# Spectral convolution of 64-channel images with linear and residual terms

A Trainium2 kernel in raw Bass, and a series of changes to it. Each change is traced through the code, then its result is given.

For each of 16 images the sync engine loads tiles of `x` into eight ring slots, and the tensor engine takes the height transform into `bank[0]` and `bank[1]`, transposes it through `hrow` into `hcol`, and takes the width transform into `bank[6]`, which the scalar engine copies into `modes`. A middle phase transposes the complex kernel rows, mixes channels per mode, splits each result into three bf16 parts in `ypart` and spreads them into `spec`, whose bytes held `hrow` and `hcol` before. The last phase walks 64 units per image: `copy_six` feeds `copies`, `inverse_w` undoes the width transform group by group, `rest` and `row_part` build `bst`, and `sum_unit` adds the height inverse to the `w_lin` product before `add_x` adds the input. Each engine runs its own instruction stream, and counting semaphores order them; on the tensor engine matmuls and transposes start and complete in program order.

## The reference

~~~python
import numpy as np
import jax
import jax.numpy as jnp
def _softmax(x, axis=-1):
    return jax.nn.softmax(x, axis=axis)
def _gelu(x):
    return jax.nn.gelu(x, approximate=True)
def _silu(x):
    return jax.nn.silu(x)
def _sigmoid(x):
    return jax.nn.sigmoid(x)
def _layernorm(x, axis=-1, eps=1e-5):
    m = jnp.mean(x, axis=axis, keepdims=True)
    v = jnp.var(x, axis=axis, keepdims=True)
    return (x - m) / jnp.sqrt(v + eps)
def _scatter_add(tgt, idx, src, axis=0):
    return tgt.at[idx].add(src)
def _segment_sum(src, seg, n):
    return jax.ops.segment_sum(src, seg, n)
kernel_name = 'mk_conv_seq_d1_conv_nhwc64_cd6556'
def setup_inputs(seed: int = 0):
    np.random.seed(seed)
    _w = jnp.asarray
    def _rec_inputs():
        import jax
        import jax.numpy as jnp
        _gk = jax.random.key(seed)
        x = -7.109e-05 + 0.9999 * jax.random.normal(jax.random.fold_in(_gk, 1), (16, 256, 256, 64), jnp.float32)
        return x
    x = _rec_inputs()
    def _L0_conv_setup():
        import jax, jax.numpy as jnp
        import numpy as np
        B, H, W, C = (16, 256, 256, 64)
        M1, M2 = (20, 20)
        key = jax.random.key(seed)
        k1, k2, k3, k4 = jax.random.split(key, 4)
        std = 5.0 / 3.0 * np.sqrt(2.0 / (C + C))
        points = jax.random.normal(k1, (B, H, W, C), dtype=jnp.float32)
        kernel_real = std * jax.random.normal(k2, (M1, M2, C, C), dtype=jnp.float32)
        kernel_imag = std * jax.random.normal(k3, (M1, M2, C, C), dtype=jnp.float32)
        w_lin = jax.random.normal(k4, (C, C), dtype=jnp.float32) / np.sqrt(C)
        return {'points': points, 'kernel_real': kernel_real, 'kernel_imag': kernel_imag, 'w_lin': w_lin}
    _L0_conv_all = _L0_conv_setup()
    _L0_conv_in = {k: v for k, v in _L0_conv_all.items() if k in ('kernel_real', 'kernel_imag', 'w_lin', )}
    del _L0_conv_all
    return {
        "x": x,
        "L0_conv_kernel_real": _L0_conv_in["kernel_real"],
        "L0_conv_kernel_imag": _L0_conv_in["kernel_imag"],
        "L0_conv_w_lin": _L0_conv_in["w_lin"],
    }
def reference(x, L0_conv_kernel_real, L0_conv_kernel_imag, L0_conv_w_lin):
    import jax
    import jax.numpy as jnp
    def _L0_conv_ref(points, kernel_real, kernel_imag, w_lin):
        import jax, jax.numpy as jnp
        import numpy as np
        B, H, W, C = (16, 256, 256, 64)
        M1, M2 = (20, 20)
        kernel = kernel_real + 1j * kernel_imag
        fft = jnp.fft.rfftn(points, axes=(1, 2))
        idx1 = jnp.concatenate([jnp.arange(H - M1 // 2, H), jnp.arange(0, M1 // 2)])
        modes = fft[:, idx1, :M2, :]
        modes = jnp.einsum('xyij,bxyj->bxyi', kernel, modes)
        Wr = W // 2 + 1
        spec = jnp.zeros((B, H, Wr, C), dtype=fft.dtype)
        spec = spec.at[:, idx1, :M2, :].set(modes)
        ifft = jnp.fft.irfftn(spec, s=(H, W), axes=(1, 2))
        return ifft + points @ w_lin.T + points
    def _gn(v, G=32, eps=1e-5):
        B_, H_, W_, C_ = v.shape
        g = v.reshape(B_, H_, W_, G, C_ // G)
        m = jnp.mean(g, axis=(1, 2, 4), keepdims=True)
        s = jnp.var(g, axis=(1, 2, 4), keepdims=True)
        return ((g - m) / jnp.sqrt(s + eps)).reshape(v.shape)
    def _ln_c(v, eps=1e-6):
        m = jnp.mean(v, axis=-1, keepdims=True)
        s = jnp.var(v, axis=-1, keepdims=True)
        return (v - m) / jnp.sqrt(s + eps)
    def _ln_t(v, eps=1e-5):
        m = jnp.mean(v, axis=-1, keepdims=True)
        s = jnp.var(v, axis=-1, keepdims=True)
        return (v - m) / jnp.sqrt(s + eps)
    def _to_tokens(v):
        B_, H_, W_, C_ = v.shape
        return v.reshape(B_, H_ * W_, C_)
    def _from_tokens(t, like):
        return t.reshape(like.shape)
    x = _L0_conv_ref(x, L0_conv_kernel_real, L0_conv_kernel_imag, L0_conv_w_lin)
    return x
_drawn_inputs = setup_inputs
def setup_inputs(seed=0):
    import zlib
    import numpy as np
    out = dict(_drawn_inputs(seed))
    spreads = {}
    factors = {}
    for name, (base, spread) in spreads.items():
        noise = np.random.default_rng([zlib.crc32(name.encode()), seed]).standard_normal(out[name].shape)
        drawn = base * np.exp(spread * noise) if base else spread * noise
        out[name] = jnp.asarray(drawn.astype(out[name].dtype))
    for name, factor in factors.items():
        out[name] = (out[name] * factor).astype(out[name].dtype)
    return out
~~~

## The kernel

This version passes the check below.

~~~python
from contextlib import ExitStack
import concourse.bass as bass
from concourse import mybir
F32 = mybir.dt.float32
BF16 = mybir.dt.bfloat16
ALU = mybir.AluOpType
P = 128
H = W = 256
C = 64
KX = 20
KP = 11
ROWS = 2 * KP - 1
MODES_Y = 20
TILE_W = 32
TILE = TILE_W * C
SLOTS = 8
TILES = 2 * W // TILE_W
UNIT = 512
UNITS = TILES * TILE // UNIT
GROUPS = 16
BROWS = 6 * ROWS
SROWS = 3 * 2 * KX
YCOLS = 4 * 2 * KX
def wait(eng, sem, value):
    if not (isinstance(value, int) and value <= 0):
        eng.wait_ge(sem, value)
def sub(base, offset, dims):
    return bass.AP(base.tensor, base.offset + offset, [list(base.ap[0])] + dims)
def spectral_conv(nc, x, k_re, k_im, w_lin, t_h, t_w, t_id, t_sel, t_iw, t_ih, t_part, out):
    NB = x.shape[0]
    BH = NB // 2
    RB = NB * YCOLS
    SB = 2 * C * ROWS
    with ExitStack() as ctx:
        def sb(name, shape, dt):
            return ctx.enter_context(nc.sbuf_tensor(name, shape, dt))
        def sem(name):
            return ctx.enter_context(nc.semaphore(name))
        bank = [ctx.enter_context(nc.psum_tensor(f"bank{i}", [P, UNIT], F32)) for i in range(8)]
        dft_h = sb("dft_h", [P, 2, 32], F32)
        dft_w = sb("dft_w", [P, 2, 4, 2 * KX], F32)
        ident = sb("ident", [P, P], F32)
        sel = sb("sel", [P, C], BF16)
        inv_w = sb("inv_w", [SROWS, 2, W], BF16)
        inv_h = sb("inv_h", [BROWS, 2, P], BF16)
        part = sb("part", [BROWS, 2], F32)
        zero = sb("zero", [P, C], F32)
        w_nat = sb("w_nat", [P, P], F32)
        w_blk = sb("w_blk", [P, P], F32)
        ring = sb("ring", [P, SLOTS * TILE], F32)
        KN = MODES_Y * C * C // P
        kbuf = [ring[:, q * 3 * KN:(q + 1) * 3 * KN] for q in range(2)]
        at = 6 * KN
        lbuf = [ring[:, at + q * 4 * KN:at + (q + 1) * 4 * KN] for q in range(2)]
        at += 8 * KN
        ypart = ring[:, at:at + RB].bitcast(BF16)
        at += RB
        ysum = ring[:, at:at + 2 * KX * NB]
        at += 2 * KX * NB
        yrest = ring[:, at:at + 2 * KX * NB]
        at += 2 * KX * NB
        yminus = ring[:, at:at + KX * NB]
        assert at + KX * NB <= SLOTS * TILE
        half_buf = sb("half_buf", [P, 2 * P * C], BF16)
        bst = [half_buf[0:BROWS, h * P * C:(h + 1) * P * C] for h in range(2)]
        modes = half_buf[:, 0:2 * 2 * KP * KX * NB].bitcast(F32)
        spec = sb("spec", [P, max(16, NB) * SB], BF16)
        hrow = spec[:, 0:2 * 16 * W].bitcast(F32)
        hcol = spec[:, 2 * 16 * W:2 * 16 * W + 4 * ROWS * C].bitcast(F32)
        xt = sb("xt", [P, 2, UNIT], F32)
        copies = sb("copies", [SROWS, 2, 8 * BROWS], BF16)
        b1 = sb("b1", [BROWS, 2, UNIT], BF16)
        brest = sb("brest", [BROWS, 2, UNIT], F32)
        b2 = sb("b2", [BROWS, 2, UNIT], BF16)
        tables_in = sem("tables_in")
        cast_in = sem("cast_in")
        w_zeroed = sem("w_zeroed")
        w_turned = sem("w_turned")
        w_ready = sem("w_ready")
        x_in = [sem(f"x_in{s}") for s in range(SLOTS)]
        h_done = sem("h_done")
        h_evac = sem("h_evac")
        turn_done = sem("turn_done")
        turn_act = sem("turn_act")
        turn_dve = sem("turn_dve")
        w_done = sem("w_done")
        modes_in = sem("modes_in")
        k_in = [sem(f"k_in{q}") for q in range(2)]
        k_neg = sem("k_neg")
        kt_group = sem("kt_group")
        kt_act = sem("kt_act")
        kt_dve = sem("kt_dve")
        mix_done = sem("mix_done")
        yminus_in = sem("yminus_in")
        ysum_in = sem("ysum_in")
        y1_in = sem("y1_in")
        yrest_in = sem("yrest_in")
        y2_in = sem("y2_in")
        y3_in = sem("y3_in")
        zeroed = sem("zeroed")
        s_done = sem("s_done")
        s_act = sem("s_act")
        s_dve = sem("s_dve")
        xt_done = sem("xt_done")
        xt_in = sem("xt_in")
        unit_done = sem("unit_done")
        added = sem("added")
        stored = [sem(f"stored{s}") for s in range(SLOTS)]
        copies_in = sem("copies_in")
        iw_done = sem("iw_done")
        b1_in = sem("b1_in")
        brest_in = sem("brest_in")
        b2_in = sem("b2_in")
        b_in = sem("b_in")
        def slot(s):
            return ring[:, s * TILE:(s + 1) * TILE]
        def x_tile(t, b, j):
            hh, wq = j % 2, j // 2
            return t[bass.ds(b, 1), hh * P:(hh + 1) * P, wq * TILE_W:(wq + 1) * TILE_W, :].rearrange(
                "b h w c -> h (b w c)")
        block = ctx.enter_context(nc.Block())
        @block.sync
        def _(sp):
            def load(b, j):
                sp.dma_start(slot(j % SLOTS), x_tile(x, b, j)).then_inc(x_in[j % SLOTS], 16)
            for dst, src in ((dft_h, t_h), (ident, t_id)):
                sp.dma_start(dst[:], src).then_inc(tables_in, 16)
            for j in range(SLOTS):
                load(0, j)
            for dst, src in ((dft_w, t_w), (part, t_part)):
                sp.dma_start(dst[:], src).then_inc(tables_in, 16)
            sp.wait_ge(w_zeroed, 1)
            for e in range(2):
                sp.dma_start(w_nat[e * C:(e + 1) * C, e * C:(e + 1) * C], w_lin).then_inc(tables_in, 16)
            def forward(b, last):
                for t in range(TILES // 2):
                    later = t + SLOTS // 2
                    if last and later >= TILES // 2:
                        break
                    sp.wait_ge(h_done, b * (TILES // 2) + t + 1)
                    for hh in range(2):
                        if later < TILES // 2:
                            load(b, 2 * later + hh)
                        else:
                            load(b + 1, 2 * (later - TILES // 2) + hh)
            with sp.Fori(0, NB - 1) as b:
                forward(b, False)
            forward(NB - 1, True)
            def kernels(q, row, order):
                for t, src in enumerate((k_im, k_re)):
                    flat = src[bass.ds(row, 1)].rearrange("x y i j -> (x y i) j").rearrange("(s p) j -> p s j", p=P)
                    dst = kbuf[q].rearrange("p (s t j) -> p s t j", t=3, j=C)[:, :, t, :]
                    sp.dma_start(dst, flat).then_inc(k_in[q], 16)
            sp.wait_ge(h_done, NB * (TILES // 2))
            kernels(0, 10, 0)
            kernels(1, 11, 1)
            sp.wait_ge(kt_group, 6)
            kernels(0, 9, 2)
            with sp.Fori(2, 10) as k:
                minus_k = sp.snap(k * -1 + 10)
                sp.wait_ge(kt_group, 6 * (2 * k - 2))
                kernels(1, 10 + k, 2 * k - 1)
                sp.wait_ge(kt_group, 6 * (2 * k - 1))
                kernels(0, minus_k, 2 * k)
            sp.wait_ge(kt_group, 6 * 18)
            kernels(1, 0, 19)
            sp.wait_ge(s_done, 8 * 10 + 4)
            for j in range(SLOTS):
                load(0, j)
            def inverse(b, first, last):
                for j in range(TILES):
                    sp.wait_ge(added, b * UNITS + 4 * (j + 1))
                    sp.dma_start(x_tile(out, b, j), slot(j % SLOTS)).then_inc(stored[j % SLOTS], 16)
                    if (first and j == 0) or (last and j + SLOTS - 1 >= TILES):
                        continue
                    before = (j - 1) % SLOTS
                    n = 2 * b + (j - 1) // SLOTS + 1
                    sp.wait_ge(stored[before], 16 * n)
                    j2 = j + SLOTS - 1
                    load(b if j2 < TILES else b + 1, j2 % TILES)
            inverse(0, True, False)
            with sp.Fori(1, NB - 1) as b:
                inverse(b, False, False)
            inverse(NB - 1, False, True)
            for s in range(SLOTS):
                sp.wait_ge(stored[s], 16 * 2 * NB)
        @block.gpsimd
        def _(pool):
            pool.memset(w_nat[:], 0.0).then_inc(w_zeroed, 1)
            for dst, src in ((sel, t_sel), (inv_w, t_iw), (inv_h, t_ih)):
                pool.dma_start(dst[:], src).then_inc(cast_in, 16)
            pool.wait_ge(h_done, NB * (TILES // 2))
            pool.memset(ypart, 0.0).then_inc(zeroed, 1)
            pool.memset(zero[:], 0.0).then_inc(zeroed, 1)
            pool.wait_ge(zeroed, 2)
            def negate(q, count):
                pool.wait_ge(k_in[q], 32 * count)
                of = kbuf[q].rearrange("p (s t j) -> p s t j", t=3, j=C)
                pool.tensor_tensor(of[:, :, 2, :], sub(zero[:], 0, [[0, 10], [1, C]]), of[:, :, 0, :],
                                   ALU.subtract).then_inc(k_neg, 1)
            negate(0, 1)
            negate(1, 1)
            negate(0, 2)
            with pool.Fori(2, 10) as k:
                negate(1, k)
                negate(0, k + 1)
            negate(1, 10)
        @block.tensor
        def _(pe):
            pe.wait_ge(tables_in, 6 * 16)
            pe.wait_ge(cast_in, 3 * 16)
            pe.transpose(bank[7][:, 0:P], w_nat[:], ident[:]).then_inc(w_turned, 1)
            def forward(b):
                for t in range(TILES // 2):
                    for hh in range(2):
                        s = 2 * (t % (SLOTS // 2)) + hh
                        pe.wait_ge(x_in[s], 16 * (2 * b + t // (SLOTS // 2) + 1))
                    if t > 1:
                        pe.wait_ge(h_evac, b * (TILES // 2) + t - 1)
                    for hh in range(2):
                        tile = slot(2 * (t % (SLOTS // 2)) + hh).rearrange("p (w c) -> p w c", c=C)
                        for g in range(4):
                            last = pe.matmul(bank[t % 2][32 * g:32 * g + 32, :], dft_h[:, hh, :],
                                             tile[:, :, 16 * g:16 * g + 16], start=hh == 0, stop=hh == 1,
                                             tile_position=(0, 32 * g))
                    last.then_inc(h_done, 1)
                pe.wait_ge(h_evac, (b + 1) * (TILES // 2))
                for j in range(8):
                    if j >= 4:
                        pe.wait_ge(turn_act if j % 2 else turn_dve, 4 * b + (j - 4) // 2 + 1)
                    wh = j // 4
                    for q in range(4):
                        c16 = 4 * (j % 4) + q
                        last = pe.transpose(bank[2 + j % 4][:, P * q:P * (q + 1)],
                                            hrow[:, c16 * W + wh * P:c16 * W + (wh + 1) * P], ident[:])
                    last.then_inc(turn_done, 1)
                pe.wait_ge(turn_act, 4 * (b + 1))
                pe.wait_ge(turn_dve, 4 * (b + 1))
                for k in range(KP):
                    rows = [(0, k)] + [(1, KP - 1 + k)] * (k > 0)
                    todo = [(wh, sc, m) for wh in range(2) for sc, m in rows]
                    for n, (wh, sc, m) in enumerate(todo):
                        for ri in range(2):
                            last = pe.matmul(bank[6][ri * C:(ri + 1) * C, 2 * KX * k:2 * KX * (k + 1)],
                                             hcol[:, (wh * ROWS + m) * C:(wh * ROWS + m + 1) * C],
                                             dft_w[:, wh, 2 * sc + ri, :],
                                             start=n == 0, stop=n == len(todo) - 1, tile_position=(0, ri * C))
                last.then_inc(w_done, 1)
                pe.wait_ge(modes_in, b + 1)
            with pe.Fori(0, NB) as b:
                forward(b)
            def turn_kernels(q, first=False):
                q, buf = q
                pe.wait_ge(k_neg, q + 1)
                for t in range(2):
                    for j in range(3):
                        if t == 0 and not first:
                            pe.wait_ge(kt_dve, 3 * q - 2 + j)
                        if t == 1:
                            pe.wait_ge(kt_act, 3 * q + j + 1)
                        for s in range(4 * j, min(4 * j + 4, 10)):
                            last = pe.transpose(bank[j][:, P * (s - 4 * j):P * (s - 4 * j + 1)],
                                                kbuf[buf][:, (3 * s + 1 - t) * C:(3 * s + 3 - t) * C], ident[:])
                        last.then_inc(kt_group, 1)
            def mix(q, k, minus):
                q, buf = q
                pe.wait_ge(kt_act, 3 * q + 3)
                pe.wait_ge(kt_dve, 3 * q + 3)
                if minus:
                    wait(pe, yminus_in, k - 1)
                else:
                    wait(pe, ysum_in, k)
                for kx in range(KX):
                    at = ((minus * KP + k) * KX + kx) * NB
                    last = pe.matmul(bank[3 + minus][:, kx * NB:(kx + 1) * NB],
                                     lbuf[buf][:, kx * P:(kx + 1) * P],
                                     modes[:, bass.ds(at, NB)], start=True, stop=True)
                last.then_inc(mix_done, 1)
            def spread(k):
                pe.wait_ge(y3_in, k + 1)
                pe.wait_ge(y1_in, k + 1)
                zero = isinstance(k, int) and k == 0
                for i in range(4 if zero else 8):
                    row, ps, bh = i // 4, i // 2 % 2, i % 2
                    wait(pe, s_dve if bh else s_act, i // 2 if zero else 4 * k - 2 + i // 2)
                    for b in range(BH):
                        o = row * RB + (bh * BH + b) * YCOLS + ps * 2 * KX
                        last = pe.matmul(bank[5 + bh][0:SROWS, b * C:(b + 1) * C], ypart[:, o:o + SROWS],
                                         sel[:], start=True, stop=True)
                    last.then_inc(s_done, 1)
            def step(k):
                turn_kernels((2 * k, 0))
                mix((2 * k - 1, 1), k, 0)
                spread(k - 1)
                turn_kernels((2 * k + 1, 1))
                mix((2 * k, 0), k, 1)
            turn_kernels((0, 0), first=True)
            turn_kernels((1, 1))
            mix((0, 0), 0, 0)
            step(1)
            with pe.Fori(2, 10) as k:
                step(k)
            mix((19, 1), 10, 1)
            spread(9)
            spread(10)
            def turn_x(U, u):
                if u % 4 == 0:
                    j = u // 4
                    n, s = U
                    pe.wait_ge(x_in[j % SLOTS], 16 * (2 * NB + 2 * n + j // SLOTS + 1))
                n, s = U
                wait(pe, xt_in, n * UNITS + u - 1)
                base = (u // 4) % SLOTS * TILE + (u % 4) * UNIT
                for q in range(4):
                    last = pe.transpose(bank[u % 2][:, P * q:P * (q + 1)],
                                        ring[:, base + P * q:base + P * (q + 1)], ident[:])
                last.then_inc(xt_done, 1)
            def inverse_w(b, half, v):
                n = (2 * b + half) * GROUPS + v
                wait(pe, brest_in, n - 1)
                pe.wait_ge(copies_in, n + 1)
                for c in range(4):
                    for ps in range(2):
                        at = (2 * c + ps) * BROWS
                        last = pe.matmul(bank[6 + v % 2][0:BROWS, c * P:(c + 1) * P],
                                         copies[:, v % 2, at:at + BROWS],
                                         inv_w[:, ps, half * P:(half + 1) * P], start=ps == 0, stop=ps == 1)
                last.then_inc(iw_done, 1)
            def sum_unit(b, u):
                j = u // 4
                hh, wq, half = j % 2, j // 2, j // 8
                if u % (UNITS // 2) == 0:
                    pe.wait_ge(b_in, (2 * b + half + 1) * GROUPS)
                wait(pe, added, b * UNITS + u - 3)
                at = (wq % 4 * TILE_W * C) + (u % 4) * UNIT
                o = bank[2 + u % 4]
                pe.matmul(o[:], inv_h[:, hh, :], bst[half][:, at:at + UNIT], start=True, stop=False)
                pe.wait_ge(xt_in, b * UNITS + u + 1)
                for q in range(4):
                    last = pe.matmul(o[:, P * q:P * (q + 1)], xt[:, u % 2, P * q:P * (q + 1)], w_blk[:],
                                     start=False, stop=q == 3)
                last.then_inc(unit_done, 1)
            def inverse(b, last):
                for u in range(UNITS):
                    if u + 1 < UNITS:
                        turn_x((b, 0), u + 1)
                    elif not last:
                        turn_x((b + 1, 0), 0)
                    if u % 2 == 0:
                        v = u // 2 % GROUPS
                        if u < UNITS // 2:
                            inverse_w(b, 1, v)
                        elif not last:
                            inverse_w(b + 1, 0, v)
                    sum_unit(b, u)
            for v in range(GROUPS):
                inverse_w(0, 0, v)
            turn_x((0, 0), 0)
            inverse(0, False)
            with pe.Fori(1, NB - 1) as b:
                inverse(b, False)
            inverse(NB - 1, True)
        def put_turned(copy, j):
            wh = j // 4
            src = bank[2 + j % 4][:].rearrange("p (q g m) -> p q g m", q=4, g=4)[:, :, :, 0:ROWS]
            return copy(sub(hcol, wh * ROWS * C + 4 * (j % 4), [[1, 4], [16, 4], [C, ROWS]]), src)
        def put_kernels(copy, t, j, buf):
            n = min(4, 10 - 4 * j)
            src = bank[j][:, 0:n * P].rearrange("p (s m i) -> p s m i", m=2, i=C)
            return copy(sub(lbuf[buf], 4 * j * 2 * P + t * C, [[2 * P, n], [P, 2], [1, C]]), src)
        def put_spread(copy, i, k):
            row, ps, bh = i // 4, i // 2 % 2, i % 2
            kyr = k + 10 * row
            src = bank[5 + bh][0:SROWS, 0:BH * C].rearrange("p (b c) -> p b c", c=C)
            return copy(sub(spec[0:SROWS, :], kyr + bh * BH * SB + ps * ROWS, [[SB, BH], [2 * ROWS, C]]), src)
        def halves(rows, rep):
            for ri in range(2):
                yield (slice(ri * C, (ri + 1) * C),
                       sub(ypart[ri * C:(ri + 1) * C, :], rep * 2 * KX + ri * KX,
                           [[RB + (1 - 2 * ri) * KX, rows], [YCOLS, NB], [1, KX]]))
        def by_image(buf, part_slice, rows):
            return sub(buf[part_slice, :], 0, [[KX * NB, rows], [1, NB], [NB, KX]])
        @block.scalar
        def _(act):
            act.wait_ge(w_turned, 1)
            act.copy(w_blk[:], bank[7][:, 0:P]).then_inc(w_ready, 1)
            def forward(b):
                for t in range(TILES // 2):
                    act.wait_ge(h_done, b * (TILES // 2) + t + 1)
                    act.copy(sub(hrow, t * TILE_W, [[1, TILE_W], [W, 16]]),
                             bank[t % 2][:].rearrange("p (w c) -> p w c", c=16)).then_inc(h_evac, 1)
                for j in range(1, 8, 2):
                    act.wait_ge(turn_done, 8 * b + j + 1)
                    put_turned(act.copy, j).then_inc(turn_act, 1)
                act.wait_ge(w_done, b + 1)
                src = bank[6][:, 0:KP * 2 * KX].rearrange("p (k s x) -> p k s x", s=2, x=KX)
                dst = modes.rearrange("p (s k x b) -> p k s x b", s=2, k=KP, b=NB)[:, :, :, :, bass.ds(b, 1)]
                for s in range(2):
                    last = act.copy(dst[:, :, s].rearrange("p k x b -> p k (x b)"), src[:, :, s])
                last.then_inc(modes_in, 1)
            with act.Fori(0, NB) as b:
                forward(b)
            def kernels(q, buf):
                wait(act, mix_done, q - 1)
                for j in range(3):
                    act.wait_ge(kt_group, 6 * q + j + 1)
                    put_kernels(act.copy, 0, j, buf).then_inc(kt_act, 1)
            def minus(k, mixed):
                act.wait_ge(mix_done, mixed)
                act.wait_ge(ysum_in, k)
                act.copy(yminus, bank[4][:, 0:KX * NB]).then_inc(yminus_in, 1)
            def parts(k, rows, s_before):
                act.wait_ge(ysum_in, k + 1)
                wait(act, s_done, s_before)
                for rep in (1, 3):
                    for ps, dst in halves(rows, rep):
                        last = act.copy(dst, by_image(ysum, ps, rows))
                last.then_inc(y1_in, 1)
                act.wait_ge(yrest_in, k + 1)
                for ps, dst in halves(rows, 2):
                    last = act.copy(dst, by_image(yrest, ps, rows))
                last.then_inc(y2_in, 1)
                for i in range(0, 4 * rows, 2):
                    act.wait_ge(s_done, s_before + i + 1)
                    put_spread(act.copy, i, k).then_inc(s_act, 1)
            act.wait_ge(zeroed, 1)
            kernels(0, 0)
            kernels(1, 1)
            kernels(2, 0)
            parts(0, 1, 0)
            kernels(3, 1)
            with act.Fori(2, 10) as k:
                minus(k - 1, 2 * k - 1)
                kernels(2 * k, 0)
                parts(k - 1, 2, 8 * k - 12)
                kernels(2 * k + 1, 1)
            minus(9, 19)
            parts(9, 2, 8 * 9 - 4)
            minus(10, 20)
            parts(10, 2, 8 * 10 - 4)
            def take_x(b, u):
                act.wait_ge(xt_done, b * UNITS + u + 1)
                wait(act, unit_done, b * UNITS + u - 1)
                act.copy(xt[:, u % 2, :], bank[u % 2][:]).then_inc(xt_in, 1)
            def first_part(b, half, v):
                n = (2 * b + half) * GROUPS + v
                act.wait_ge(iw_done, n + 1)
                wait(act, brest_in, n - 1)
                act.copy(b1[:, v % 2, :], bank[6 + v % 2][0:BROWS, :]).then_inc(b1_in, 1)
            def second_part(b, half, v):
                n = (2 * b + half) * GROUPS + v
                act.wait_ge(brest_in, n + 1)
                wait(act, b_in, n - 1)
                act.copy(b2[:, v % 2, :], brest[:, v % 2, :]).then_inc(b2_in, 1)
            def inverse(b, last):
                for u in range(UNITS):
                    if u + 1 < UNITS:
                        take_x(b, u + 1)
                    elif not last:
                        take_x(b + 1, 0)
                    v = u // 2 % GROUPS
                    step = second_part if u % 2 else first_part
                    if u < UNITS // 2:
                        step(b, 1, v)
                    elif not last:
                        step(b + 1, 0, v)
            first_part(0, 0, 0)
            for v in range(GROUPS):
                if v + 1 < GROUPS:
                    first_part(0, 0, v + 1)
                second_part(0, 0, v)
            take_x(0, 0)
            inverse(0, False)
            with act.Fori(1, NB - 1) as b:
                inverse(b, False)
            inverse(NB - 1, True)
        @block.vector
        def _(dve):
            def exact_copy(dst, src):
                return dve.tensor_scalar(dst, src, 1.0, None, ALU.mult)
            def forward(b):
                for j in range(0, 8, 2):
                    dve.wait_ge(turn_done, 8 * b + j + 1)
                    put_turned(dve.tensor_copy, j).then_inc(turn_dve, 1)
                dve.wait_ge(w_done, b + 1)
            with dve.Fori(0, NB) as b:
                forward(b)
            def kernels(q, buf):
                wait(dve, mix_done, q - 1)
                for j in range(3):
                    dve.wait_ge(kt_group, 6 * q + 3 + j + 1)
                    put_kernels(dve.tensor_copy, 1, j, buf).then_inc(kt_dve, 1)
            yk = bank[3][:, 0:KX * NB]
            row = [ysum[:, r * KX * NB:(r + 1) * KX * NB] for r in range(2)]
            def combine(k):
                if isinstance(k, int) and k == 0:
                    dve.wait_ge(mix_done, 1)
                    dve.tensor_copy(row[0], yk).then_inc(ysum_in, 1)
                elif isinstance(k, int) and k == 10:
                    dve.wait_ge(yminus_in, 10)
                    dve.tensor_copy(row[0], yminus)
                    dve.tensor_scalar(row[1][0:C, :], yminus[0:C, :], -1.0, None, ALU.mult)
                    dve.tensor_copy(row[1][C:P, :], yminus[C:P, :]).then_inc(ysum_in, 1)
                else:
                    dve.wait_ge(mix_done, 2 * k)
                    dve.wait_ge(yminus_in, k)
                    dve.tensor_tensor(row[0], yk, yminus, ALU.add)
                    dve.tensor_tensor(row[1][0:C, :], yk[0:C, :], yminus[0:C, :], ALU.subtract)
                    dve.tensor_tensor(row[1][C:P, :], yminus[C:P, :], yk[C:P, :],
                                      ALU.subtract).then_inc(ysum_in, 1)
            def parts(k, rows, s_before):
                dve.wait_ge(y1_in, k + 1)
                for ps, y1 in halves(rows, 1):
                    last = dve.tensor_tensor(by_image(yrest, ps, rows), by_image(ysum, ps, rows), y1, ALU.subtract)
                last.then_inc(yrest_in, 1)
                dve.wait_ge(y2_in, k + 1)
                for (ps, y2), (_, y3) in zip(halves(rows, 2), halves(rows, 0)):
                    last = dve.tensor_tensor(y3, by_image(yrest, ps, rows), y2, ALU.subtract)
                last.then_inc(y3_in, 1)
                for i in range(1, 4 * rows, 2):
                    dve.wait_ge(s_done, s_before + i + 1)
                    put_spread(exact_copy, i, k).then_inc(s_dve, 1)
            kernels(0, 0)
            kernels(1, 1)
            combine(0)
            kernels(2, 0)
            parts(0, 1, 0)
            kernels(3, 1)
            with dve.Fori(2, 10) as k:
                combine(k - 1)
                kernels(2 * k, 0)
                parts(k - 1, 2, 8 * k - 12)
                kernels(2 * k + 1, 1)
            combine(9)
            parts(9, 2, 8 * 9 - 4)
            combine(10)
            parts(10, 2, 8 * 10 - 4)
            def copy_six(b, half, v):
                n = (2 * b + half) * GROUPS + v
                wait(dve, iw_done, n - 1)
                src = sub(spec[0:SROWS, :], b * SB + 8 * v * ROWS, [[ROWS, 8], [0, 6], [1, ROWS]])
                exact_copy(copies[:, v % 2, :].rearrange("p (a r k) -> p a r k", r=6, k=ROWS),
                           src).then_inc(copies_in, 1)
            def rest(b, half, v):
                n = (2 * b + half) * GROUPS + v
                dve.wait_ge(b1_in, n + 1)
                wait(dve, b_in, n - 1)
                dve.scalar_tensor_tensor(brest[:, v % 2, :], b1[:, v % 2, :], part[:, 0:1],
                                         bank[6 + v % 2][0:BROWS, :], ALU.mult, ALU.add).then_inc(brest_in, 1)
            def row_part(b, half, v):
                n = (2 * b + half) * GROUPS + v
                dve.wait_ge(b2_in, n + 1)
                dve.scalar_tensor_tensor(sub(bst[half], 4 * v, [[1, 4], [C, P]]),
                                         b2[:, v % 2, :].rearrange("p (c w) -> p c w", c=4), part[:, 1:2],
                                         brest[:, v % 2, :].rearrange("p (c w) -> p c w", c=4),
                                         ALU.mult, ALU.add).then_inc(b_in, 1)
            def add_x(b, u):
                j = u // 4
                at = j % SLOTS * TILE + (u % 4) * UNIT
                dve.wait_ge(unit_done, b * UNITS + u + 1)
                dve.tensor_tensor(ring[:, at:at + UNIT], bank[2 + u % 4][:], ring[:, at:at + UNIT],
                                  ALU.add).then_inc(added, 1)
            def inverse(b, last):
                for u in range(UNITS):
                    v = u // 2 % GROUPS
                    step = row_part if u % 2 else rest
                    if u < UNITS // 2:
                        step(b, 1, v)
                    elif not last:
                        step(b + 1, 0, v)
                    if u % 2 == 0:
                        ahead = u // 2 + 2 + GROUPS
                        if ahead < 2 * GROUPS:
                            copy_six(b, 1, ahead % GROUPS)
                        elif not last:
                            copy_six(b + 1, ahead // GROUPS - 2, ahead % GROUPS)
                    add_x(b, u)
            dve.wait_ge(s_act, 4 * 10 + 2)
            dve.wait_ge(s_dve, 4 * 10 + 2)
            copy_six(0, 0, 0)
            copy_six(0, 0, 1)
            rest(0, 0, 0)
            for v in range(GROUPS):
                if v + 2 < GROUPS:
                    copy_six(0, 0, v + 2)
                if v + 1 < GROUPS:
                    rest(0, 0, v + 1)
                row_part(0, 0, v)
            copy_six(0, 1, 0)
            copy_six(0, 1, 1)
            inverse(0, False)
            with dve.Fori(1, NB - 1) as b:
                inverse(b, False)
            inverse(NB - 1, True)
def tables():
    import numpy as np
    def parts(a):
        a = a.astype(np.float32)
        p = []
        for _ in range(3):
            p.append(((a.view(np.uint32) + 0x8000) & 0xFFFF0000).view(np.float32))
            a = a - p[-1]
        return p
    def angle(f, n):
        return 2 * np.pi * (np.outer(f, n) % 256) / 256
    n = np.arange(256)
    k, kx = np.arange(KP), np.arange(KX)
    row_h = np.concatenate([np.cos(angle(k, n)), np.sin(angle(k[1:], n))])
    t_h = np.zeros((P, 2, 32), np.float32)
    t_h[:, :, 0:ROWS] = row_h.reshape(ROWS, 2, P).transpose(2, 1, 0)
    c, s = np.cos(angle(kx, n)), np.sin(angle(kx, n))
    v = np.stack([np.stack([c, c]), np.stack([-s, -s]), np.stack([-s, s]), np.stack([-c, c])])
    t_w = v.reshape(4, 2 * KX, 2, P).transpose(3, 2, 0, 1).astype(np.float32)
    weight = np.where(kx == 0, 1.0, 2.0)[:, None] / (H * W)
    g = parts(np.concatenate([weight * c, -weight * s]))
    t_iw = np.stack([np.concatenate([g[0], g[0], g[0]]), np.concatenate([g[1], g[1], g[2]])], 1)
    f = parts(row_h)
    t_ih = np.concatenate([f[0], f[0], f[0], f[1], f[1], f[2]]).reshape(BROWS, 2, P)
    p = np.array([[0, 0], [-1, 0], [-1, -1], [0, 0], [-1, 0], [0, 0]], np.float32)
    t_part = np.repeat(p, ROWS, axis=0)
    t_sel = np.concatenate([np.eye(C), np.eye(C)]).astype(np.float32)
    return dict(t_h=t_h, t_w=t_w, t_id=np.eye(P, dtype=np.float32), t_sel=t_sel, t_iw=t_iw, t_ih=t_ih, t_part=t_part)
def kernel(x, L0_conv_kernel_real, L0_conv_kernel_imag, L0_conv_w_lin):
    import numpy as np
    import concourse.bacc as bacc
    from concourse.bass_utils import run_bass_kernel_spmd
    nc = bacc.Bacc("TRN2", target_bir_lowering=False, num_devices=1)
    given = dict(x=x, k_re=L0_conv_kernel_real, k_im=L0_conv_kernel_imag, w_lin=L0_conv_w_lin)
    arrays, args = {}, {}
    for name, a in {**given, **tables()}.items():
        a = np.ascontiguousarray(a)
        arrays[f"in_{name}"] = a
        args[name] = nc.dram_tensor(f"in_{name}", a.shape, mybir.dt.from_np(a.dtype), kind="ExternalInput").ap()
    args["out"] = nc.dram_tensor("out_y", args["x"].shape, F32, kind="ExternalOutput").ap()
    spectral_conv(nc, **args)
    r = run_bass_kernel_spmd(nc, [arrays], core_ids=[0])
    return r.results[0]["out_y"]
~~~

## The check

Each version is built for the chip and then run in the instruction-level simulator with its race detector on. The run must end, and the outputs must be finite and agree with the reference within bounds. A version can fail by a data race (a PSUM bank conflict among them), a semaphore race, a deadlock, NaN or inf, wrong values, a read of memory that it has not written, or a refusal by the build. The simulator fills memory that was never written with NaN and refuses most reads of bytes that still belong to an earlier tile.

## Change 1, to the kernel above

~~~diff
--- before.py
+++ after.py
@@ -73,7 +73,6 @@
         brest = sb("brest", [BROWS, 2, UNIT], F32)
         b2 = sb("b2", [BROWS, 2, UNIT], BF16)
         tables_in = sem("tables_in")
-        cast_in = sem("cast_in")
         w_zeroed = sem("w_zeroed")
         w_turned = sem("w_turned")
         w_ready = sem("w_ready")
@@ -127,7 +126,7 @@
                 sp.dma_start(dst[:], src).then_inc(tables_in, 16)
             for j in range(SLOTS):
                 load(0, j)
-            for dst, src in ((dft_w, t_w), (part, t_part)):
+            for dst, src in ((dft_w, t_w), (sel, t_sel), (inv_w, t_iw), (inv_h, t_ih), (part, t_part)):
                 sp.dma_start(dst[:], src).then_inc(tables_in, 16)
             sp.wait_ge(w_zeroed, 1)
             for e in range(2):
@@ -187,8 +186,6 @@
         @block.gpsimd
         def _(pool):
             pool.memset(w_nat[:], 0.0).then_inc(w_zeroed, 1)
-            for dst, src in ((sel, t_sel), (inv_w, t_iw), (inv_h, t_ih)):
-                pool.dma_start(dst[:], src).then_inc(cast_in, 16)
             pool.wait_ge(h_done, NB * (TILES // 2))
             pool.memset(ypart, 0.0).then_inc(zeroed, 1)
             pool.memset(zero[:], 0.0).then_inc(zeroed, 1)
@@ -207,8 +204,7 @@
             negate(1, 10)
         @block.tensor
         def _(pe):
-            pe.wait_ge(tables_in, 6 * 16)
-            pe.wait_ge(cast_in, 3 * 16)
+            pe.wait_ge(tables_in, 9 * 16)
             pe.transpose(bank[7][:, 0:P], w_nat[:], ident[:]).then_inc(w_turned, 1)
             def forward(b):
                 for t in range(TILES // 2):
@@ -236,6 +232,7 @@
                     last.then_inc(turn_done, 1)
                 pe.wait_ge(turn_act, 4 * (b + 1))
                 pe.wait_ge(turn_dve, 4 * (b + 1))
+                pe.wait_ge(modes_in, b)
                 for k in range(KP):
                     rows = [(0, k)] + [(1, KP - 1 + k)] * (k > 0)
                     todo = [(wh, sc, m) for wh in range(2) for sc, m in rows]
@@ -246,7 +243,6 @@
                                              dft_w[:, wh, 2 * sc + ri, :],
                                              start=n == 0, stop=n == len(todo) - 1, tile_position=(0, ri * C))
                 last.then_inc(w_done, 1)
-                pe.wait_ge(modes_in, b + 1)
             with pe.Fori(0, NB) as b:
                 forward(b)
             def turn_kernels(q, first=False):
@@ -385,10 +381,12 @@
             act.wait_ge(w_turned, 1)
             act.copy(w_blk[:], bank[7][:, 0:P]).then_inc(w_ready, 1)
             def forward(b):
+                act.wait_ge(turn_done, 8 * b)
                 for t in range(TILES // 2):
                     act.wait_ge(h_done, b * (TILES // 2) + t + 1)
                     act.copy(sub(hrow, t * TILE_W, [[1, TILE_W], [W, 16]]),
                              bank[t % 2][:].rearrange("p (w c) -> p w c", c=16)).then_inc(h_evac, 1)
+                act.wait_ge(w_done, b)
                 for j in range(1, 8, 2):
                     act.wait_ge(turn_done, 8 * b + j + 1)
                     put_turned(act.copy, j).then_inc(turn_act, 1)
@@ -568,13 +566,15 @@
                         step(b, 1, v)
                     elif not last:
                         step(b + 1, 0, v)
-                    if u % 2 == 0:
-                        ahead = u // 2 + 2 + GROUPS
-                        if ahead < 2 * GROUPS:
-                            copy_six(b, 1, ahead % GROUPS)
+                    add_x(b, u)
+                    if u % 2:
+                        after = u // 2 + 1 + GROUPS
+                        if after < 2 * GROUPS:
+                            copy_six(b, 1, after % GROUPS)
+                        elif not last and after < 3 * GROUPS:
+                            copy_six(b + 1, 0, after % GROUPS)
                         elif not last:
-                            copy_six(b + 1, ahead // GROUPS - 2, ahead % GROUPS)
-                    add_x(b, u)
+                            copy_six(b + 1, 1, 0)
             dve.wait_ge(s_act, 4 * 10 + 2)
             dve.wait_ge(s_dve, 4 * 10 + 2)
             copy_six(0, 0, 0)
@@ -587,19 +587,20 @@
                     rest(0, 0, v + 1)
                 row_part(0, 0, v)
             copy_six(0, 1, 0)
-            copy_six(0, 1, 1)
             inverse(0, False)
             with dve.Fori(1, NB - 1) as b:
                 inverse(b, False)
             inverse(NB - 1, True)
 def tables():
+    import ml_dtypes
     import numpy as np
+    bf16 = ml_dtypes.bfloat16
     def parts(a):
         a = a.astype(np.float32)
         p = []
         for _ in range(3):
-            p.append(((a.view(np.uint32) + 0x8000) & 0xFFFF0000).view(np.float32))
-            a = a - p[-1]
+            p.append(a.astype(bf16))
+            a = a - p[-1].astype(np.float32)
         return p
     def angle(f, n):
         return 2 * np.pi * (np.outer(f, n) % 256) / 256
@@ -618,7 +619,7 @@
     t_ih = np.concatenate([f[0], f[0], f[0], f[1], f[1], f[2]]).reshape(BROWS, 2, P)
     p = np.array([[0, 0], [-1, 0], [-1, -1], [0, 0], [-1, 0], [0, 0]], np.float32)
     t_part = np.repeat(p, ROWS, axis=0)
-    t_sel = np.concatenate([np.eye(C), np.eye(C)]).astype(np.float32)
+    t_sel = np.concatenate([np.eye(C), np.eye(C)]).astype(bf16)
     return dict(t_h=t_h, t_w=t_w, t_id=np.eye(P, dtype=np.float32), t_sel=t_sel, t_iw=t_iw, t_ih=t_ih, t_part=t_part)
 def kernel(x, L0_conv_kernel_real, L0_conv_kernel_imag, L0_conv_w_lin):
     import numpy as np
~~~

The change loads host-made bf16 tables on the sync queue, moves the tensor engine's `modes_in` wait, adds two scalar-engine waits, and issues `copy_six` one group ahead after `add_x`. Two things are to be checked: whether `bank[6]` and `hrow` are rewritten only after the previous image's readers finish, and whether each `inverse_w` finds its own group in `copies` without a circular wait.

Image b's matmuls into `bank[6]` stand behind `pe.wait_ge(modes_in, b)`, and the scalar engine raises `modes_in` once per image on its last copy out of that bank, so image b-1 is out. `act.wait_ge(turn_done, 8 * b)` asks for all eight transpose groups of image b-1 before `hrow` is rewritten. Both values come from image b-1, so neither wait closes a circle. `mix` waits for `kt_act` at 3, raised behind the scalar engine's loop in a strict FIFO queue. The nine sync loads give 9 * 16, and each copies equal dtypes.

Let n = (2b + half) * 16 + v. The prologue copies groups 0 to 16, and unit 2m+1 copies 32b+17+m for m = 0 to 31, in the last image for m = 0 to 14. Increment n+1 is therefore group n, the count `inverse_w` asks for. `wait(dve, iw_done, n - 1)` covers group n-2, the last reader of that half.

Group 32b+17+m is copied after `add_x` of unit 2m+1. Its `sum_unit` precedes, on the tensor engine, the `inverse_w` of unit 2m+2 that needs the group, and the copy's own `iw_done` wait asks for groups up to n-2, so no circle forms.

Verdict: it passes the check.

Result: the version passed the check.

## Change 2, on top of change 1

~~~diff
--- before.py
+++ after.py
@@ -232,7 +232,6 @@
                     last.then_inc(turn_done, 1)
                 pe.wait_ge(turn_act, 4 * (b + 1))
                 pe.wait_ge(turn_dve, 4 * (b + 1))
-                pe.wait_ge(modes_in, b)
                 for k in range(KP):
                     rows = [(0, k)] + [(1, KP - 1 + k)] * (k > 0)
                     todo = [(wh, sc, m) for wh in range(2) for sc, m in rows]
@@ -243,6 +242,7 @@
                                              dft_w[:, wh, 2 * sc + ri, :],
                                              start=n == 0, stop=n == len(todo) - 1, tile_position=(0, ri * C))
                 last.then_inc(w_done, 1)
+                pe.wait_ge(modes_in, b + 1)
             with pe.Fori(0, NB) as b:
                 forward(b)
             def turn_kernels(q, first=False):
@@ -381,12 +381,10 @@
             act.wait_ge(w_turned, 1)
             act.copy(w_blk[:], bank[7][:, 0:P]).then_inc(w_ready, 1)
             def forward(b):
-                act.wait_ge(turn_done, 8 * b)
                 for t in range(TILES // 2):
                     act.wait_ge(h_done, b * (TILES // 2) + t + 1)
                     act.copy(sub(hrow, t * TILE_W, [[1, TILE_W], [W, 16]]),
                              bank[t % 2][:].rearrange("p (w c) -> p w c", c=16)).then_inc(h_evac, 1)
-                act.wait_ge(w_done, b)
                 for j in range(1, 8, 2):
                     act.wait_ge(turn_done, 8 * b + j + 1)
                     put_turned(act.copy, j).then_inc(turn_act, 1)
~~~

The change returns the tensor engine's `modes_in` wait to the end of `forward` and removes the scalar engine's waits on `turn_done` and `w_done` for the previous image. Two things are to be checked: whether the scalar engine rewrites `hrow` only after the previous image's transposes have read it, and whether its `put_turned` writes `hcol` only after the previous image's matmuls have read it.

The scalar engine's first copy of image b into `hrow` waits for `h_done` at 8b + 1. The tensor engine raises `h_done` eight times per image, so this count comes from image b's own first height matmuls. In the tensor engine's program they follow image b-1's eight transpose groups, its width matmuls and its `modes_in` wait. Matmuls complete in program order there, so for image 1 the value 9 means that image 0's transposes have finished reading `hrow`.

The scalar engine's first `put_turned` of image b is j = 1 and waits for `turn_done` at 8b + 2. Image b-1 ends at 8b, so this is image b's second transpose group, which stands behind image b-1's `KP` loop, the reader of `hcol`. Each write therefore follows those reads.

`bank[6]` is covered as well: the tensor engine leaves image b only at `modes_in` = b+1, raised by the last copy out of that bank. That copy waits for `w_done` at b+1, and the scalar engine's earlier waits of image b are for `h_done` and `turn_done`; the tensor engine has already issued all of these, so no circle forms.

Verdict: it passes the check.

Result: the version passed the check.

## Change 3, on top of change 1

~~~diff
--- before.py
+++ after.py
@@ -381,12 +381,10 @@
             act.wait_ge(w_turned, 1)
             act.copy(w_blk[:], bank[7][:, 0:P]).then_inc(w_ready, 1)
             def forward(b):
-                act.wait_ge(turn_done, 8 * b)
                 for t in range(TILES // 2):
                     act.wait_ge(h_done, b * (TILES // 2) + t + 1)
                     act.copy(sub(hrow, t * TILE_W, [[1, TILE_W], [W, 16]]),
                              bank[t % 2][:].rearrange("p (w c) -> p w c", c=16)).then_inc(h_evac, 1)
-                act.wait_ge(w_done, b)
                 for j in range(1, 8, 2):
                     act.wait_ge(turn_done, 8 * b + j + 1)
                     put_turned(act.copy, j).then_inc(turn_act, 1)
@@ -477,10 +475,10 @@
             def exact_copy(dst, src):
                 return dve.tensor_scalar(dst, src, 1.0, None, ALU.mult)
             def forward(b):
+                dve.wait_ge(w_done, b)
                 for j in range(0, 8, 2):
                     dve.wait_ge(turn_done, 8 * b + j + 1)
                     put_turned(dve.tensor_copy, j).then_inc(turn_dve, 1)
-                dve.wait_ge(w_done, b + 1)
             with dve.Fori(0, NB) as b:
                 forward(b)
             def kernels(q, buf):
~~~

The change removes two scalar-engine waits from `forward` and moves the Vector engine's `w_done` wait to the start of its `forward`, with the value `b`. Two things are to be checked: whether `hrow` and `hcol` are rewritten only after the previous image's transposes and matmuls finish, and whether the Vector engine's first writes to `spec` after the loop follow the last reads of `hcol`.

`hrow` is written by the scalar engine behind `h_done` at 8b + t + 1, which only image b's height matmuls reach. Those follow image b-1's transposes in the tensor engine's program, and matmuls complete in that order, so the old `hrow` has been read. `hcol` is written by both engines behind `turn_done` at 8b + j + 1, raised by image b's transposes, which follow image b-1's width matmuls. On the Vector engine `dve.wait_ge(w_done, b)` asks for the same matmuls directly. Image b-1 raised that count, so the wait needs nothing from image b, and image b's `turn_dve` can still reach 4(b + 1).

After its loop the Vector engine goes through `kernels`, whose first wait is `kt_group` at 4, and later to `parts(0, 1, 0)`. Its first `put_spread`, i = 1, waits for `s_done` at 0 + 1 + 1 = 2. The matmuls of `spread` raise that count and come behind the whole 16-image loop on the tensor engine. Image 15's reads of `hcol` are complete by then, although no wait for `w_done` at 16 remains on the Vector engine.

Verdict: it passes the check.

Result: the version passed the check.

## Change 4, to the kernel above

~~~diff
--- before.py
+++ after.py
@@ -568,13 +568,15 @@
                         step(b, 1, v)
                     elif not last:
                         step(b + 1, 0, v)
-                    if u % 2 == 0:
-                        ahead = u // 2 + 2 + GROUPS
-                        if ahead < 2 * GROUPS:
-                            copy_six(b, 1, ahead % GROUPS)
+                    add_x(b, u)
+                    if u % 2:
+                        after = u // 2 + 1 + GROUPS
+                        if after < 2 * GROUPS:
+                            copy_six(b, 1, after % GROUPS)
+                        elif not last and after < 3 * GROUPS:
+                            copy_six(b + 1, 0, after % GROUPS)
                         elif not last:
-                            copy_six(b + 1, ahead // GROUPS - 2, ahead % GROUPS)
-                    add_x(b, u)
+                            copy_six(b + 1, 1, 0)
             dve.wait_ge(s_act, 4 * 10 + 2)
             dve.wait_ge(s_dve, 4 * 10 + 2)
             copy_six(0, 0, 0)
@@ -587,7 +589,6 @@
                     rest(0, 0, v + 1)
                 row_part(0, 0, v)
             copy_six(0, 1, 0)
-            copy_six(0, 1, 1)
             inverse(0, False)
             with dve.Fori(1, NB - 1) as b:
                 inverse(b, False)
~~~

The change moves `copy_six` in the Vector engine's `inverse` behind `add_x` on odd units, one group ahead, and drops the initial `copy_six(0, 1, 1)`. Two things are to be checked: whether the n-th increment of `copies_in` still belongs to the group that `inverse_w` waits for, across halves and images, and whether the waits among `add_x`, `copy_six` and `inverse_w` form no cycle.

Number the groups n = (2b + half) * 16 + v. The prologue now makes 17 calls of `copy_six`, n = 0 to 16. In `inverse`, unit u = 2m+1 has `after` = m + 17. For 17 to 31 the call is n = 32b + `after`; for 32 to 47 it is half 0 of image b+1, the same number; for 48 it is `copy_six(b + 1, 1, 0)`, n = 32b + 48. The next image starts at 32(b+1) + 17 = 32b + 49. No group is skipped or repeated, so increment n+1 is group n, matching `pe.wait_ge(copies_in, n + 1)`. The last image stops at 480 + 31 = 511, the last of 512 groups.

`inverse_w` at unit 2m+2 needs group 32b+17+m. The Vector engine copies it after `add_x` of unit 2m+1, which needs that unit's `sum_unit`, earlier on the tensor engine. The copy's own wait, `iw_done` at n-1, needs groups up to n-2, finished two `inverse_w` calls before. It also frees that half of `copies`. Every dependence points backwards, so no cycle exists.

Verdict: it passes the check.

Result: the version passed the check.

## Change 5, on top of change 2

~~~diff
--- before.py
+++ after.py
@@ -597,8 +597,8 @@
         a = a.astype(np.float32)
         p = []
         for _ in range(3):
-            p.append(a.astype(bf16))
-            a = a - p[-1].astype(np.float32)
+            p.append(((a.view(np.uint32) + 0x8000) & 0xFFFF0000).view(np.float32))
+            a = a - p[-1]
         return p
     def angle(f, n):
         return 2 * np.pi * (np.outer(f, n) % 256) / 256
~~~

The change makes `parts` return float32 arrays rounded by bit masking in place of bf16 arrays. Two things are to be checked: whether the sync-queue `dma_start` calls may load `t_iw` and `t_ih` into `inv_w` and `inv_h` with the dtypes both sides now have, and whether the three rounded parts are each exactly representable in bf16.

`t_iw` is built by `np.concatenate` and `np.stack` from `g`, the list that `parts` returns, and `t_ih` comes from `f` through `np.concatenate`. With the masked arrays viewed as `np.float32`, both tables are float32, and `mybir.dt.from_np(a.dtype)` declares their DRAM tensors as float32. `inv_w` and `inv_h` are allocated as `BF16`. The sync loop runs `sp.dma_start(dst[:], src)` over `dft_w`, `sel`, `inv_w`, `inv_h`, `part`. `dft_w` is float32 on both sides and `sel` is bf16 on both sides, so the first pair that differs is `inv_w` with `t_iw`.

The Trainium skill's page "DMA: Bandwidth & Descriptors" ties a cast during a DMA to descriptors generated by GpSimd, and says that this is enforced at build time. The sync queue cannot convert, so the build refuses this `dma_start`; `inv_h` would meet the same rule next.

The mask 0xFFFF0000 keeps sign, 8 exponent bits and 7 mantissa bits, so every part is a bf16 value exactly. The second place holds, but the rule looks at dtypes, not values, and the kernel is never built.

Verdict: the build refuses it.

Result: the version was refused by the build.

~~~text
ValueError: only gpsimd can initiate dmas that cast (dtypes that differ, or float32r to float32r), but attempted to cast in_=AP(tensor=DRamTensorHandle(name='in_t_iw', shape=VecI64([120, 2, 256]), dtype=dt.float32, base_partition=0, manual_sbuf_range=None, manual_base_name=None, donated_from=None), offset=0, ap=[[512, 120], [256, 2], [1, 256]], const_val=None, runtime_checks=(), dep_tracking_offset=None) to out=AP(tensor=SBTensorHandle(name='inv_w', shape=VecI64([120, 2, 256]), dtype=dt.bfloat16, base_partition=0, manual_sbuf_range=None, manual_base_name=None, donated_from=None), offset=0, ap=[[512, 120], [256, 2], [1, 256]], const_val=None, runtime_checks=(), dep_tracking_offset=None)
  line 634, in kernel: spectral_conv(nc, **args)
  line 121, in spectral_conv: @block.sync
  line 130, in _: sp.dma_start(dst[:], src).then_inc(tables_in, 16)
~~~

## Change 6, on top of change 2

~~~diff
--- before.py
+++ after.py
@@ -126,7 +126,7 @@
                 sp.dma_start(dst[:], src).then_inc(tables_in, 16)
             for j in range(SLOTS):
                 load(0, j)
-            for dst, src in ((dft_w, t_w), (sel, t_sel), (inv_w, t_iw), (inv_h, t_ih), (part, t_part)):
+            for dst, src in ((dft_w, t_w), (part, t_part)):
                 sp.dma_start(dst[:], src).then_inc(tables_in, 16)
             sp.wait_ge(w_zeroed, 1)
             for e in range(2):
~~~

The change removes `sel`, `inv_w` and `inv_h` from the list of tables that the sync engine loads. Two things are to be checked: whether `tables_in` can still reach the value that the tensor engine waits for before its first transpose, and whether `sel`, `inv_w` and `inv_h` are written before `spread`, `inverse_w` and `sum_unit` read them.

`tables_in` is raised by 16 for each table load and each `w_lin` load of the sync engine. The diff leaves `dft_h` and `ident`, then `dft_w` and `part`, then two copies of `w_lin` into `w_nat`: six loads, 6 × 16 = 96. The tensor engine's first line is `pe.wait_ge(tables_in, 9 * 16)`, which asks for 144. All six loads are issued: gpsimd's first memset raises `w_zeroed`, so the sync engine passes its one wait on the way.

The rest of the core then closes around that wait. The sync engine enters `forward` and waits for `h_done` at 1, which only matmuls behind the stuck transpose raise. The scalar engine waits for `w_turned` at 1, attached to that transpose. Gpsimd waits for `h_done` at 16 × 8 = 128. The Vector engine waits for `turn_done` at 1. All four need the tensor engine, and the tensor engine needs 48 more counts from the removed loads.

The removed line also held the loads of `sel`, `inv_w` and `inv_h`, so their readers would find unwritten bytes. That fault lies in later phases, which the stopped tensor engine never enters.

Verdict: it deadlocks.

Result: the version deadlocked.

~~~text
DeadlockException: Deadlock detected!
simulate(): machine quiescent with 13 timeline(s) still parked — deadlock:
  The program has branches, so an instruction said to be still to come may never run.
  Core 0: PE is stuck at I-619 (Matmult, kernel.py:208): tables_in (Sem100) is 96 and must be >= 144. Everything found on this core that adds to it has run; SP I-66 (DMACopy, kernel.py:133) is the last in program order.
  Core 0: ACT is stuck at I-5357 (TensorCopy, kernel.py:382): w_turned (Sem102) is 0 and must be >= 1. PE I-619 (Matmult, kernel.py:208) would add 1, but PE is stuck at it.
  Core 0: PL is stuck at I-588 (Memset, kernel.py:190): h_done (Sem112) is 0 and must be >= 128. PE I-640 (Matmult, kernel.py:219) would add 1, but comes 12 instructions after I-619, where PE is stuck; 7 more instructions would add to it.
[cut]
~~~

## Change 7, to the kernel above

~~~diff
--- before.py
+++ after.py
@@ -246,7 +246,6 @@
                                              dft_w[:, wh, 2 * sc + ri, :],
                                              start=n == 0, stop=n == len(todo) - 1, tile_position=(0, ri * C))
                 last.then_inc(w_done, 1)
-                pe.wait_ge(modes_in, b + 1)
             with pe.Fori(0, NB) as b:
                 forward(b)
             def turn_kernels(q, first=False):
~~~

The change removes the tensor engine's `modes_in` wait from the end of each image's `forward`. Two things are to be checked: whether the next image's matmuls into `bank[6]` start only after the scalar engine has copied the previous image out of it, and whether `mix` reads `modes` only after the copies of all images have landed.

Image b+1's matmuls into `bank[6]` stand behind `pe.wait_ge(turn_act, 4 * (b + 1))`, which for that image asks for 4b + 8. The scalar engine raises `turn_act` four times per image, in `put_turned` for j = 1, 3, 5, 7, so the count is complete only with image b+1's fourth copy. In the scalar engine's stream this copy follows image b's two copies from `bank[6]` into `modes`. The Trainium skill's page "PSUM — Partial Sum Buffer" calls the ScalarE queue strict FIFO, so those reads come before the increment and the bank is free.

`mix((0, 0), 0, 0)` is the first reader of `modes`, and it begins with `pe.wait_ge(kt_act, 3 * q + 3)`, that is 3. The scalar engine raises `kt_act` in `kernels(0, 0)`, after its 16-image loop, so the third increment follows every copy into `modes`, image 15's included.

The next writer of `bank[6]` after the loop is `spread`, which waits for `y1_in` at 1, raised by the scalar engine's `parts` after the same loop. The removed wait was implied at every use.

Verdict: it passes the check.

Result: the version passed the check.

## Change 8, on top of change 1

~~~diff
--- before.py
+++ after.py
@@ -477,10 +477,10 @@
             def exact_copy(dst, src):
                 return dve.tensor_scalar(dst, src, 1.0, None, ALU.mult)
             def forward(b):
+                dve.wait_ge(w_done, b)
                 for j in range(0, 8, 2):
                     dve.wait_ge(turn_done, 8 * b + j + 1)
                     put_turned(dve.tensor_copy, j).then_inc(turn_dve, 1)
-                dve.wait_ge(w_done, b + 1)
             with dve.Fori(0, NB) as b:
                 forward(b)
             def kernels(q, buf):
~~~

The change moves the Vector engine's `w_done` wait from the end of `forward` to its start and lowers its value from `b + 1` to `b`. Two things are to be checked: whether `put_turned` writes `hcol` only after the previous image's matmuls have read it, and whether the last image's matmuls finish before the Vector engine's `put_spread` writes `spec`, which shares bytes with `hcol`.

In image b the Vector engine writes four of the eight `hcol` pieces, j = 0, 2, 4, 6. They now stand behind `dve.wait_ge(w_done, b)`. `w_done` rises once per image, with the last width matmul, so the value b means that images 0 to b-1 have finished reading `hcol`. The tensor engine raises count b before it starts image b. Image b's matmuls wait for `turn_dve` at 4(b + 1), which the Vector engine supplies after that earlier count, and for `modes_in` at b, so the moved wait closes no circle. The scalar engine's four pieces keep `act.wait_ge(w_done, b)`.

For image 15 the Vector engine leaves its loop without asking for `w_done` at 16. Its later waits include `kt_group` at 4, `mix_done` at 1 in `combine(0)`, and, before the first `put_spread` into `spec`, `s_done` at 2. Each of these is raised by transposes or matmuls that follow the 16-image loop in the tensor engine's program. Matmuls complete in that order, so by `s_done` = 2 image 15's matmuls have read `hcol`, and its bytes may be rewritten.

Verdict: it passes the check.

Result: the version passed the check.
